# A change to a kernel

A Trainium2 kernel in raw Bass. Each change is traced through the code before it is run; then its result is given, and at the end why.

## The inputs

From the reference program:

~~~python
kernel_name = 'mk_flamingo_gated_d1_seqx_r8_5c1ed3'
~~~

The reference program's inputs, by name, type and shape:

~~~text
x: float32 [32, 128, 128]
ctx_1024: float32 [32, 128, 128]
mask_BxSxS2_bk1: bool [32, 128, 128]
g_xattn: float32 [1]
g_ffn: float32 [1]
L0_xattn_Wq: float32 [128, 128]
L0_xattn_bq: float32 [128]
L0_xattn_Wk: float32 [128, 128]
L0_xattn_bk: float32 [128]
L0_xattn_Wv: float32 [128, 128]
L0_xattn_bv: float32 [128]
L0_xattn_Wo: float32 [128, 128]
L0_xattn_bo: float32 [128]
L0_ffn_Wg: float32 [128, 8]
L0_ffn_bg: float32 [8]
L0_ffn_Wt: float32 [128, 1]
L0_ffn_bt: float32 [1]
L0_ffn_W1: float32 [8, 128, 512]
L0_ffn_b1: float32 [8, 512]
L0_ffn_W2: float32 [8, 512, 128]
L0_ffn_b2: float32 [8, 128]
~~~

## The kernel

This version passes the check below. Parts that the changes do not touch are left out, as marked.

~~~python
from contextlib import ExitStack
import concourse.bass as bass
from concourse import mybir
F32 = mybir.dt.float32
F32R = mybir.dt.float32r
BF16 = mybir.dt.bfloat16
U8 = mybir.dt.uint8
I32 = mybir.dt.int32
ALU = mybir.AluOpType
ACT = mybir.ActivationFunctionType
AX = mybir.AxisListType
P = 128
B, S, D = 32, 128, 128
H, HD = 16, 8
E, FF = 8, 512
TOK = B * S
GB = 2
GT = GB * S
NG = B // GB
SLABS, ROWS = 4, 4
# ... lines 21 to 28 left out
NGATE = E + 1
EPS = 1e-5
SCALE = float(HD) ** -0.5
# ... lines 32 to 43 stand in the diff
    n_nxt = len(order) - n_prv - n_cur
    at = present.index(what) + 1
    if cur is None and prv is None:
        return at
    if cur is None:
        return n_nxt * NG + n_cur * NG + n_prv * (NG - 1) + at
    if nxt is None:
        return n_nxt * NG + n_cur * (NG - 1) + n_prv * (NG - 2) + at
# ... lines 52 to 59 stand in the diff
    phase_b = ExitStack()
    with ctx:
        def sb(name, shape, dt, stack=ctx):
            return stack.enter_context(nc.sbuf_tensor(name, shape, dt))
        def sem(name):
            return ctx.enter_context(nc.semaphore(name))
        x_all = sb("x_all", [P, B, D], F32)
        x2_high = sb("x2_high", [P, TOK], F32R)
        x2_low = sb("x2_low", [P, TOK], F32R)
# ... lines 69 to 72 left out
        ident = sb("ident_sb", [P, P], F32)
        ident_b = sb("ident_b", [P, P], BF16)
        gates = sb("gates", [P, 2], F32)
        tanh_g = sb("tanh_g", [P, 2], F32)
        def sa(name, shape, dt):
            return sb(name, shape, dt, phase_a)
        k_masked = sa("k_masked", [P, SLABS, ROWS, GT], F32R)
        q_masked = sa("q_masked", [P, SLABS, ROWS, GT], F32R)
        k_stack = sa("k_stack", [P, SLABS, GT], F32R)
        q_stack = sa("q_stack", [P, SLABS, GT], F32R)
        k_cur = sa("k_cur", [P, SLABS, GT], F32R)
        probs = sa("probs", [P, 2, 8 * S], F32)
        v_pad = sa("v_pad", [P, GB, H, 32], F32)
        ctx_sb = sa("ctx_sb", [P, GB, D], F32)
        xn = sa("xn", [P, GB, D], F32)
        xT_high = sa("xT_high", [P, GT], F32R)
# ... lines 89 to 95 stand in the diff
        masked_ident = sa("masked_ident", [P, P], BF16)
        wqk_raw = probs[:, 0, 0:2 * SLABS * P]
        wv_raw = probs[:, 1, 0:P]
        wqk_high = sa("wqk_high", [P, 2 * SLABS * P], F32R)
        wqk_low = sa("wqk_low", [P, 2 * SLABS * P], F32R)
        wv_high = sa("wv_high", [P, P], F32R)
        wv_low = sa("wv_low", [P, P], F32R)
        wo_sb = sa("wo_sb", [P, P], F32)
        bqk = sa("bqk", [P, 2 * SLABS], F32)
        bqk_low = sa("bqk_low", [P, 2 * SLABS], F32)
        low_rows = sa("low_rows_sb", [P, 2 * SLABS], F32)
        bv_row = sa("bv_row", [P, P], F32)
        bo_row = sa("bo_row", [P, P], F32)
        bg_row = sa("bg_row", [P, NGATE], F32)
        wg_sb = sa("wg_sb", [P, NGATE], F32)
# ... lines 111 to 115 left out
        neg_max = sa("neg_max", [P, GB, H], F32)
        max_parts = sa("max_parts", [P, GB, 2 * H], F32R)
        maxT = sa("maxT", [2 * H, GT], F32R)
        headsT = sa("headsT", [P, GB, 2 * P], F32)
        sums_r = sa("sums_r", [P, GB * H], F32)
        merged = sa("merged", [P, GB * H, HD], F32)
        mergedT = sa("mergedT", [P, GT], F32)
        x_biased = sa("x_biased", [P, GB, D], F32)
# ... lines 124 to 126 left out
        x2n = sa("x2n", [P, GB, D], F32)
        x2T = sa("x2T_sb", [P, GT], F32)
        w_raw = sa("w_raw", [P, 512], F32)
        logits = sa("logits", [P, B, NGATE], F32)
# ... lines 131 to 145 left out
        weighted = sbb("weighted", [P, 2, BT], F32)
        yT = sbb("yT", [P, BT], F32)
        y_out = sbb("y_out", [P, TPB, D], F32)
# ... lines 149 to 156 stand in the diff
        ps_w = psum_b.enter_context(nc.psum_tensor("ps_w", [P, BT], F32))
        ps_t = psum_b.enter_context(nc.psum_tensor("ps_t", [P, TPB, D], F32))
        ps_y = psum_b.enter_context(nc.psum_tensor("ps_y", [P, 2, BT], F32))
        psum_b.close()
        psum_g = ExitStack()
        ps_wT = psum_g.enter_context(nc.psum_tensor("ps_wT", [P, 4, 1024], BF16))
        psum_g.close()
        x_in = sem("x_in")
        x_rest_in = sem("x_rest_in")
        waited = sem("waited")
        wts_in = sem("wts_in")
        ctx_in = sem("ctx_in")
# ... lines 169 to 171 left out
        const_pool = sem("const_pool")
# ... lines 173 to 178 left out
        ln1_done = sem("ln1_done")
        pad_done = sem("pad_done")
        xn_scaled = sem("xn_scaled")
# ... lines 182 to 189 stand in the diff
        pv_done = [sem("pv0_done"), sem("pv1_done")]
        headsT_done = sem("headsT_done")
        km_in = sem("km_in")
        kcur_in = sem("kcur_in")
        qm_in = sem("qm_in")
        max_in = sem("max_in")
        maxhigh_done = sem("maxhigh_done")
        max_done = sem("max_done")
        recip_done = sem("recip_done")
        merged_done = sem("merged_done")
        biased_done = sem("biased_done")
# ... lines 201 to 205 left out
        x2n_done = sem("x2n_done")
        x2T_done = sem("x2T_done")
        x2high_done = sem("x2high_done")
        x2low_done = sem("x2low_done")
# ... lines 210 to 231 left out
        block = ctx.enter_context(nc.Block())
        N_WTS = 14 * 16
        def settle(eng):
# ... lines 235 to 247 stand in the diff
            if not (isinstance(n, int) and n <= 0):
                eng.wait_ge(s, n)
        def fill_T(cur, b):
            return cur * (2 * GB) + (GB + b + 1)
        def fill_N(cur, b):
            return b + 1 if cur is None else cur * (2 * GB) + (2 * GB + b + 1)
        def natural_over(group):
            return group * (2 * GB) + GB
        def loop(eng, body):
# ... lines 257 to 273 left out
        def _(sp):
# ... lines 275 to 287 left out
            sp.dma_start(bo_row[:], a["bo"].partition_broadcast(P)).then_inc(wts_in, 16)
            sp.dma_start(wo_sb[:], a["woT"]).then_inc(wts_in, 16)
            sp.dma_start(wg_sb[:], a["wg"]).then_inc(wts_in, 16)
            sp.dma_start(bg_row[:], a["bg"].partition_broadcast(P)).then_inc(wts_in, 16)
# ... lines 292 to 294 left out
            sp.dma_start(x_all[:, GB:, :], a["x"][GB * S:, :].rearrange("(b p) d -> p b d", p=P)).then_inc(x_rest_in, 16)
            def body(prv, cur, nxt):
                it = (prv, cur, nxt)
# ... lines 298 to 309 stand in the diff
                        settle(sp)
                    else:
                        sp.wait_ge(pad_done, 2)
# ... lines 313 to 321 stand in the diff
                        settle(sp)
                    sp.dma_start(k_cur[:].bitcast(F32), k_stack[:].bitcast(F32)).then_inc(kcur_in, 16)
                    for r in range(ROWS):
                        rows = slice(32 * r, 32 * r + 24)
                        sp.dma_start(q_masked[rows, :, r, :].bitcast(F32), q_stack[rows, :, :].bitcast(F32)).then_inc(qm_in, 16)
                    dyn = prv is not None and not isinstance(prv, int)
                    ahead = cur + 2 if dyn else nxt + 1
                    at = bass.ds(ahead, 1) if dyn else ahead
                    misc_wait_full(sp, "ctxT", it)
                    settle(sp)
                    sp.dma_start(ctx_sb[:], ctx_v[at]).then_inc(ctx_in, 16)
# ... lines 333 to 346 left out
        def _(pool):
# ... lines 348 to 353 left out
            for n, (lo, hi) in enumerate(((0, GB), (GB, B))):
                pool.wait_ge(ln1_aggr, hi)
                nc.gpsimd.tensor_scalar(rstd[:, lo:hi], mean_var[:, lo:hi, 1], EPS, 1.0, ALU.add, ALU.mult).then_inc(ln1_pool, 1)
# ... lines 357 to 359 left out
                nc.gpsimd.tensor_tensor(shift[:, lo:hi], mean_var[:, lo:hi, 0], rstd[:, lo:hi], ALU.mult).then_inc(ln1_pool, 1)
                pool.wait_ge(ln1_pool, 4 * n + 3)
                nc.gpsimd.tensor_scalar(shift[:, lo:hi], shift[:, lo:hi], -1.0, 0.0, ALU.mult, ALU.add).then_inc(ln1_pool, 1)
                pool.wait_ge(ln1_pool, 4 * n + 4)
                if n == 0:
                    for b in range(GB):
                        nc.gpsimd.tensor_scalar(xn[:, b, :], x_all[:, b, :], rstd[:, b:b + 1], shift[:, b:b + 1],
                                                ALU.mult, ALU.add).then_inc(xn_done, 1)
                    pool.wait_ge(wts_in, N_WTS)
# ... lines 369 to 380 stand in the diff
                                                ALU.mult).then_inc(xn_scaled, 1)
                        pool.wait_ge(xn_scaled, cur + 1)
# ... lines 383 to 388 stand in the diff
                    nc.gpsimd.tensor_tensor(rstd2[:], rstd2[:], power[:, 0:GB], ALU.pow).then_inc(rstd2_done, 1)
                if nxt is not None:
                    if cur is not None:
                        pool.wait_ge(scores_full[1], natural_over(cur))
                        settle(pool)
# ... lines 394 to 403 stand in the diff
                    pool.wait_ge(wsplit_high, nxt + 1)
                    settle(pool)
                    nc.gpsimd.tensor_tensor(w_low[:, bass.ds(nxt, 1), :], w_raw[:],
                                            w_high[:, bass.ds(nxt, 1), :].bitcast(F32), ALU.subtract).then_inc(wsplit_done, 1)
                    if cur is not None:
# ... lines 409 to 414 stand in the diff
            pool.wait_ge(x2high_done, NG)
            nc.gpsimd.memset(expert_wT[:], 0.0).then_inc(wT_zeroed, 1)
            nc.gpsimd.dma_start(sel_words[:], a["sel"]).then_inc(sel_in, 16)
            pool.wait_ge(sel_in, 16)
            nc.gpsimd.tensor_copy(sel[:].rearrange("p e m -> p (e m)"), sel_words[:].bitcast(U8)).then_inc(sel_done, 1)
            def body_b(g):
                for e in range(1, E):
# ... lines 422 to 424 left out
                    nc.gpsimd.tensor_tensor(yT[:], yT[:], weighted[:, e % 2, :], ALU.add).then_inc(added, 1)
            loop_b(pool, body_b)
        @block.scalar
        def _(act):
            act.wait_ge(wts_in, N_WTS)
            nc.scalar.activation(tanh_g[:], gates[:], ACT.Tanh).then_inc(qk_w_done, 1)
            nc.scalar.activation(wqk_high[:, SLABS * P:], wqk_raw[:, SLABS * P:], ACT.Copy).then_inc(qk_w_done, 1)
            nc.scalar.activation(wqk_high[:, 0:SLABS * P], wqk_raw[:, 0:SLABS * P], ACT.Copy).then_inc(qk_w_done, 1)
            nc.scalar.activation(wv_high[:], wv_raw, ACT.Copy).then_inc(qk_w_done, 1)
            nc.scalar.activation(ident_b[:], ident[:], ACT.Copy).then_inc(const_act, 1)
            nc.scalar.activation(masked_ident[:], ident[:], ACT.Copy, scale=MASKED).then_inc(const_act, 1)
            def exp_half(cur, b, u):
                act.wait_ge(scores_full[u], fill_T(cur, b))
                wait_count(act, pv_done[u], cur * GB + b)
                nc.scalar.activation(probs[:, u, :], scores[:, 2 * u:2 * u + 2, :].rearrange("p a c -> p (a c)"),
# ... lines 440 to 476 stand in the diff
            nc.scalar.activation(g_thr[:], logits[:, :, E], ACT.Exp, scale=-1.0).then_inc(g_act, 1)
            act.wait_ge(wT_zeroed, 1)
            for q in range(4):
                act.wait_ge(g_full, q + 1)
                nc.scalar.activation(expert_wT[0:3 * E, 1024 * q:1024 * (q + 1)], ps_wT[0:3 * E, q, :], ACT.Copy).then_inc(g_copied, 1)
            wait_spare_loads(act)
            def body_b(g):
                for j in range(CH):
# ... lines 485 to 487 left out
                    nc.scalar.activation(h_sb[:, j % HBUF, :], ps_h[:, j % 4, :], ACT.Gelu_apprx_tanh,
                                         bias=b1_sb[:, j:j + 1]).then_inc(h_done, 1)
# ... lines 490 to 495 left out
        def _(dve):
            def ln1(lo, hi):
                for t in range(lo, hi):
                    nc.vector.bn_stats(stats[:, t, :], x_all[:, t, :]).then_inc(ln1_stats, 1)
                for t in range(lo, hi):
                    dve.wait_ge(ln1_stats, t + 1)
                    nc.vector.bn_aggr(mean_var[:, t, :], stats[:, t, :]).then_inc(ln1_aggr, 1)
# ... lines 503 to 505 left out
            ln1(0, GB)
            dve.wait_ge(wts_in, N_WTS)
            nc.vector.tensor_tensor(bqk_low[:], bqk[:], low_rows[:], ALU.mult).then_inc(bias_low_done, 1)
            dve.wait_ge(qk_w_done, 4)
            nc.vector.tensor_tensor(wqk_low[:], wqk_raw, wqk_high[:].bitcast(F32), ALU.subtract).then_inc(qk_w_done, 1)
            nc.vector.tensor_tensor(wv_low[:], wv_raw, wv_high[:].bitcast(F32), ALU.subtract).then_inc(qk_w_done, 1)
            def max_half(cur, b, u):
                dve.wait_ge(scores_full[u], fill_N(cur, b))
                nc.vector.tensor_reduce(neg_max[:, b, 8 * u:8 * u + 8],
                                        scores[:, 2 * u:2 * u + 2, :].rearrange("p a (r k) -> p (a r) k", k=S),
# ... lines 516 to 549 stand in the diff
                        settle(dve)
                        t = bass.ds(prv * GB + b, 1)
# ... lines 552 to 599 stand in the diff
                    settle(dve)
                    nc.vector.bn_aggr(mean_var2[:, b, :], stats2[:, b, :]).then_inc(aggr2_done, 1)
                dve.wait_ge(aggr2_done, prv * GB + GB)
                nc.vector.tensor_scalar(rstd2[:], mean_var2[:, :, 1], EPS, None, ALU.add).then_inc(var2_done, 1)
            loop(dve, body)
            steps = [0]
            def step(ins):
                steps[0] += 1
                ins.then_inc(g_dve, 1)
                dve.wait_ge(g_dve, steps[0])
            wide = [P, B, E]
# ... lines 611 to 649 left out
            def body_b(g):
                def high(j):
                    dve.wait_ge(h_done, g * CH + (j + 1))
                    wait_count(dve, w2_done, g * CH + (j - HBUF + 1))
                    V.tensor_copy(h_high[:, j % HBUF, :], h_sb[:, j % HBUF, :]).then_inc(high2_done, 1)
# ... lines 655 to 659 left out
                for j in range(CH):
                    if j + 1 < CH:
                        high(j + 1)
                    low(j)
                    if j == 2 and not (isinstance(g, int) and g == 0):
# ... lines 665 to 671 left out
        @block.tensor
        def _(pe):
# ... lines 674 to 773 stand in the diff
                    dst = scores[:, s, :].rearrange("p (r q) -> p r q", r=ROWS)
                    mm(dst, k_cur[:, s, b * S:(b + 1) * S], q_masked[:, s, :, b * S:(b + 1) * S], start=True, stop=False)
                    ins = mm(dst, mask_cur[:, b, :], masked_ident[:].unsqueeze(1).to_broadcast([P, ROWS, P]),
                             start=False, stop=True)
# ... lines 778 to 807 stand in the diff
            pe.wait_ge(g_dve, 20)
            for q in range(4):
                for k in range(8):
                    ins = nc.tensor.transpose(ps_wT[0:3 * E, q, k * P:(k + 1) * P], w_parts[:, 8 * q + k, :], ident_b[:])
                ins.then_inc(g_full, 1)
# ... lines 813 to 815 left out
            pe.wait_ge(x2low_done, NG)
            pe.wait_ge(x2high_done, NG)
            def second(g, j):
# ... lines 819 to 823 left out
                dst = ps_y[:, e % 2, :]
                cols = slice(f * P, (f + 1) * P)
# ... lines 826 to 828 left out
            def untranspose(g):
                pe.wait_ge(added, (g + 1) * (E - 1))
                wait_count(pe, t_read, g)
                for t in range(TPB):
                    ins = nc.tensor.transpose(ps_t[:, t, :], yT[:, t * P:(t + 1) * P], ident[:])
                ins.then_inc(t_full, 1)
            def body_b(g):
                for j in range(CH):
# ... lines 837 to 839 left out
                    cols = slice(f * P, (f + 1) * P)
# ... lines 841 to 855 left out
def kernel(**inputs):
# ... lines 857 to 860 left out
    def stack(w, axis_last):
        w = w.reshape(SLABS, ROWS, HD, axis_last)
        out = np.zeros((SLABS, ROWS, COMBOS, HD, axis_last), w.dtype)
        for c in range(3):
            out[:, :, c] = w
# ... lines 866 to 872 stand in the diff
    sel = np.zeros((P, E, P), np.uint8)
    for e in range(E):
        for j in range(3):
            sel[E * j + e, e, :] = 1
    w2 = v["L0_ffn_W2"].reshape(E, FC, P, D).transpose(0, 2, 1, 3).reshape(E, P, FC * D)
    arrays = {
        "x": v["x"].reshape(TOK, D),
        "ctx": v["ctx_1024"].reshape(TOK, D),
        "mask": v["mask_BxSxS2_bk1"].view(np.int32),
        "wqk": np.concatenate([stack(v["L0_xattn_Wq"], D).T, stack(v["L0_xattn_Wk"], D).T], 1),
        "bqk": np.concatenate([bk.reshape(SLABS, P), bq.reshape(SLABS, P)], 0).T,
# ... lines 884 to 909 left out
~~~

## The check

Each version is built for the chip and then run in the instruction-level simulator with its race detector on. The run must end, and the outputs must be finite and agree with the reference within bounds. A version can fail by a data race, a semaphore race, a deadlock, NaN or inf, wrong values, a read of memory that it has not written, or a refusal by the build. The simulator fills memory that was never written with NaN and refuses most reads of bytes that still belong to an earlier tile.

## Change 1, to the kernel above

~~~diff
--- before.py
+++ after.py
@@ -32,12 +32,16 @@
 MASKED = -(2.0 ** 126)
 MAX_THRESHOLD = 0.125
 NW = 2 * E
-BANK0 = ["xT", "p0", "p2", "p3", "p5", "p7", "heads"]
-BANK1 = ["ctxT", "p1", "max", "p4", "p6", "v", "merged", "wo", "x2T", "gate"]
+BANKS = [["max", "p23", "x2T", "gate", "merged"],
+         ["ctxT", "p01", "p67", "heads"],
+         ["xT", "p45", "v", "wo"]]
 OF_CUR = {"max", "heads", "merged", "wo"}
 OF_PRV = {"x2T", "gate"}
-def fills(order, what, it):
+def bank_of(what):
+    return [what in order for order in BANKS].index(True)
+def fills(what, it):
     prv, cur, nxt = it
+    order = BANKS[bank_of(what)]
     present = [w for w in order if (prv if w in OF_PRV else cur if w in OF_CUR else nxt) is not None]
     n_prv = sum(w in OF_PRV for w in order)
     n_cur = sum(w in OF_CUR for w in order)
@@ -52,8 +56,6 @@
     if prv is None:
         return n_nxt + at
     return cur * len(order) + (n_nxt - n_prv + at)
-def bank_of(what):
-    return 0 if what in BANK0 else 1
 def gated_block(nc, a):
     ctx = ExitStack()
     phase_a = ExitStack()
@@ -89,7 +91,7 @@
         xT_low = sa("xT_low", [P, GT], F32R)
         ctxT_high = sa("ctxT_high", [P, GT], F32R)
         ctxT_low = sa("ctxT_low", [P, GT], F32R)
-        part = sa("part", [P, 2, GT], F32R)
+        part = sa("part", [P, 4, GT], F32R)
         mask_words = sa("mask_words", [P, GB, S // 4], I32)
         mask_nxt = sa("mask_nxt", [P, GB, S], BF16)
         mask_cur = sa("mask_cur", [P, GB, S], BF16)
@@ -149,8 +151,8 @@
         phase_b.close()
         psum_a = ExitStack()
         scores = psum_a.enter_context(nc.psum_tensor("scores", [P, 4, 512], F32))
-        misc = psum_a.enter_context(nc.psum_tensor("misc", [P, 2, 512], F32))
-        heads = psum_a.enter_context(nc.psum_tensor("heads", [P, GB, 512], F32))
+        misc = psum_a.enter_context(nc.psum_tensor("misc", [P, 3, 512], F32))
+        heads = psum_a.enter_context(nc.psum_tensor("heads", [P, GB, 256], F32))
         psum_a.close()
         psum_b = ExitStack()
         ps_h = psum_b.enter_context(nc.psum_tensor("ps_h", [P, 4, BT], F32))
@@ -182,8 +184,8 @@
         xn_done = sem("xn_done")
         high_done = sem("high_done")
         part_done = sem("part_done")
-        misc_full = [sem("misc0_full"), sem("misc1_full")]
-        misc_read = [sem("misc0_read"), sem("misc1_read")]
+        misc_full = [sem("misc0_full"), sem("misc1_full"), sem("misc2_full")]
+        misc_read = [sem("misc0_read"), sem("misc1_read"), sem("misc2_read")]
         scores_full = [sem("scores0_full"), sem("scores1_full")]
         scores_read = [sem("scores0_read"), sem("scores1_read")]
         probs_done = [sem("probs0_done"), sem("probs1_done")]
@@ -235,13 +237,13 @@
             eng.sem_inc(waited, 1)
         def misc_wait_full(eng, what, it):
             k = bank_of(what)
-            eng.wait_ge(misc_full[k], fills([BANK0, BANK1][k], what, it))
+            eng.wait_ge(misc_full[k], fills(what, it))
         def misc_wait_read(eng, what, it):
             k = bank_of(what)
-            eng.wait_ge(misc_read[k], fills([BANK0, BANK1][k], what, it))
+            eng.wait_ge(misc_read[k], fills(what, it))
         def misc_wait_free(eng, what, it):
             k = bank_of(what)
-            n = fills([BANK0, BANK1][k], what, it)
+            n = fills(what, it)
             if not (isinstance(n, int) and n == 1):
                 eng.wait_ge(misc_read[k], n - 1)
         def wait_count(eng, s, n):
@@ -298,12 +300,13 @@
                 if cur is not None:
                     misc_wait_read(sp, "max", it)
                     settle(sp)
-                    for r in range(ROWS):
-                        for j in range(2):
-                            sp.dma_start(q_masked[32 * r + 24 + j:32 * r + 25 + j, :, r, :].bitcast(F32),
-                                         maxT[H * j + SLABS * r:H * j + SLABS * r + SLABS, :].bitcast(F32)).then_inc(max_in, 16)
-                if nxt is not None:
-                    misc_wait_read(sp, "p3", it)
+                    for j in range(2):
+                        sp.dma_start(q_masked[24 + j:25 + j, :, :, :].rearrange("p s r q -> p (s r) q").bitcast(F32),
+                                     maxT[H * j:H * j + H, :].bitcast(F32)).then_inc(max_in, 16)
+                if nxt is not None:
+                    misc_wait_read(sp, "p01", it)
+                    settle(sp)
+                    misc_wait_read(sp, "p23", it)
                     settle(sp)
                     if cur is not None:
                         sp.wait_ge(scores_full[1], natural_over(cur))
@@ -313,9 +316,9 @@
                     for r in range(ROWS):
                         rows = slice(32 * r, 32 * r + 32)
                         sp.dma_start(k_masked[rows, :, r, :].bitcast(F32), k_stack[rows, :, :].bitcast(F32)).then_inc(km_in, 16)
-                    misc_wait_read(sp, "p6", it)
+                    misc_wait_read(sp, "p45", it)
                     settle(sp)
-                    misc_wait_read(sp, "p7", it)
+                    misc_wait_read(sp, "p67", it)
                     settle(sp)
                     if cur is not None:
                         sp.wait_ge(scores_full[1], fill_T(cur, GB - 1))
@@ -369,12 +372,11 @@
                     pool.wait_ge(qk_w_done, 1)
                     nc.gpsimd.tensor_scalar(bo_row[:], bo_row[:], tanh_g[:, 0:1], 0.0, ALU.mult, ALU.add).then_inc(const_pool, 1)
             def body(prv, cur, nxt):
-                it = (prv, cur, nxt)
                 if nxt is not None:
                     if cur is not None:
                         last = {None: (None, None, 0), 0: (None, 0, 1)}.get(prv if prv is None or isinstance(prv, int) else "x")
-                        n = fills(BANK0, "xT", last) if last else (cur - 1) * len(BANK0) + fills(BANK0, "xT", (0, 0, 0))
-                        pool.wait_ge(misc_full[0], n)
+                        k = bank_of("xT")
+                        pool.wait_ge(misc_full[k], fills("xT", last) if last else (cur - 1) * len(BANKS[k]) + fills("xT", (0, 0, 0)))
                         settle(pool)
                         ts = bass.ds(cur * GB + GB, GB)
                         nc.gpsimd.tensor_tensor(xn[:], x_all[:, ts, :], rstd[:, ts].unsqueeze(2).to_broadcast([P, GB, D]),
@@ -383,6 +385,12 @@
                         settle(pool)
                         nc.gpsimd.tensor_tensor(xn[:], xn[:], shift[:, ts].unsqueeze(2).to_broadcast([P, GB, D]),
                                                 ALU.add).then_inc(xn_done, GB)
+                if cur is not None:
+                    if not (isinstance(cur, int) and cur == 0):
+                        pool.wait_ge(misc_read[2], fills("xT" if nxt is not None else "wo", (prv, cur, nxt)) - 1)
+                        settle(pool)
+                    nc.gpsimd.tensor_tensor(x_biased[:], x_all[:, bass.ds(cur * GB, GB), :],
+                                            bo_row[:].unsqueeze(1).to_broadcast([P, GB, D]), ALU.add).then_inc(biased_done, 1)
                 if prv is not None:
                     pool.wait_ge(var2_done, prv + 1)
                     settle(pool)
@@ -394,10 +402,6 @@
                     pool.wait_ge(mask_in, 16 * nxt + 16)
                     settle(pool)
                     nc.gpsimd.tensor_copy(mask_nxt[:], mask_words[:].bitcast(U8)).then_inc(masknxt_done, 1)
-                if cur is not None:
-                    nc.gpsimd.tensor_tensor(x_biased[:], x_all[:, bass.ds(cur * GB, GB), :],
-                                            bo_row[:].unsqueeze(1).to_broadcast([P, GB, D]), ALU.add).then_inc(biased_done, 1)
-                if nxt is not None:
                     pool.wait_ge(w_in, 16 * nxt + 16)
                     settle(pool)
                     nc.gpsimd.tensor_copy(w_high[:, bass.ds(nxt, 1), :], w_raw[:]).then_inc(wsplit_high, 1)
@@ -409,6 +413,11 @@
                         pool.wait_ge(scores_full[1], fill_T(cur, GB - 1))
                         settle(pool)
                     nc.gpsimd.tensor_copy(mask_cur[:], mask_words[:].bitcast(U8)).then_inc(maskcur_done, 1)
+                if prv is not None:
+                    pool.wait_ge(x2high_done, prv + 1)
+                    settle(pool)
+                    nc.gpsimd.tensor_tensor(x2_low[:, bass.ds(prv * GT, GT)], x2T[:],
+                                            x2_high[:, bass.ds(prv * GT, GT)].bitcast(F32), ALU.subtract).then_inc(x2low_done, 1)
             pool.wait_ge(const_pool, 5)
             loop(pool, body)
             wait_spare_loads(pool)
@@ -440,37 +449,53 @@
                                      ACT.Exp, scale=SCALE).then_inc(scores_read[u], 1)
             def body(prv, cur, nxt):
                 it = (prv, cur, nxt)
-                if nxt is not None:
-                    misc_wait_full(act, "xT", it)
-                    nc.scalar.activation(xT_high[:], misc[:, 0, 0:GT], ACT.Copy).then_inc(high_done, 1)
-                    misc_wait_full(act, "ctxT", it)
-                    nc.scalar.activation(ctxT_high[:], misc[:, 1, 0:GT], ACT.Copy).then_inc(high_done, 1)
+                def high(dst, what):
+                    misc_wait_full(act, what, it)
+                    nc.scalar.activation(dst[:], misc[:, bank_of(what), 0:GT], ACT.Copy).then_inc(high_done, 1)
+                def parts(i):
+                    what = f"p{i}{i + 1}"
+                    misc_wait_full(act, what, it)
+                    if i >= SLABS:
+                        misc_wait_read(act, f"p{i - 4}{i - 3}", it)
+                    for k in range(2):
+                        nc.scalar.activation(part[:, (i + k) % 4, :], misc[:, bank_of(what), k * GT:(k + 1) * GT], ACT.Identity,
+                                             scale=low_rows[:, i + k:i + k + 1],
+                                             bias=bqk_low[:, i + k:i + k + 1]).then_inc(part_done, 1)
+                if nxt is not None:
+                    high(ctxT_high, "ctxT")
+                if cur is not None:
+                    misc_wait_full(act, "max", it)
+                    wait_count(act, max_in, cur * 32)
+                    nc.scalar.activation(maxT[:], misc[0:2 * H, bank_of("max"), 0:GT], ACT.Copy).then_inc(misc_read[0], 1)
+                if nxt is not None:
+                    high(xT_high, "xT")
                     if cur is None:
                         act.wait_ge(bias_low_done, 1)
-                for i in range(2 * SLABS):
-                    if i == SLABS - 1 and cur is not None:
-                        misc_wait_full(act, "max", it)
-                        wait_count(act, max_in, cur * (2 * ROWS * 16))
-                        nc.scalar.activation(maxT[:], misc[0:2 * H, 1, 0:GT], ACT.Copy).then_inc(misc_read[1], 1)
-                    if nxt is not None:
-                        misc_wait_full(act, f"p{i}", it)
-                        nc.scalar.activation(part[:, i % 2, :], misc[:, bank_of(f"p{i}"), 0:GT], ACT.Identity,
-                                             scale=low_rows[:, i:i + 1], bias=bqk_low[:, i:i + 1]).then_inc(part_done, 1)
-                if cur is not None:
-                    for b in range(GB):
-                        for u in range(2):
-                            exp_half(cur, b, u)
-                    for b in range(GB):
-                        act.wait_ge(pv_done[1], cur * GB + (b + 1))
-                        nc.scalar.activation(headsT[:, b, :], heads[:, b, 0:2 * P], ACT.Copy).then_inc(headsT_done, 1)
-                    misc_wait_full(act, "merged", it)
-                    nc.scalar.activation(mergedT[:], misc[:, 1, 0:GT], ACT.Copy).then_inc(misc_read[1], 1)
+                    parts(0)
+                    parts(2)
+                if cur is not None:
+                    exp_half(cur, 0, 0)
+                if nxt is not None:
+                    parts(4)
+                if cur is not None:
+                    exp_half(cur, 0, 1)
+                if nxt is not None:
+                    parts(6)
+                if cur is not None:
+                    exp_half(cur, 1, 0)
+                    exp_half(cur, 1, 1)
                 if prv is not None:
                     misc_wait_full(act, "x2T", it)
                     wait_count(act, x2low_done, prv)
-                    nc.scalar.activation(x2T[:], misc[:, 1, 0:GT], ACT.Copy).then_inc(misc_read[1], 1)
+                    nc.scalar.activation(x2T[:], misc[:, bank_of("x2T"), 0:GT], ACT.Copy).then_inc(misc_read[0], 1)
+                if prv is not None:
                     misc_wait_read(act, "x2T", it)
                     nc.scalar.activation(x2_high[:, bass.ds(prv * GT, GT)], x2T[:], ACT.Copy).then_inc(x2high_done, 1)
+                if cur is not None:
+                    act.wait_ge(pv_done[1], cur * GB + GB)
+                    nc.scalar.activation(headsT[:], heads[:], ACT.Copy).then_inc(headsT_done, 1)
+                    misc_wait_full(act, "merged", it)
+                    nc.scalar.activation(mergedT[:], misc[:, bank_of("merged"), 0:GT], ACT.Copy).then_inc(misc_read[0], 1)
             loop(act, body)
             act.wait_ge(g_dve, 2)
             nc.scalar.activation(g_exp[:], g_exp[:], ACT.Exp).then_inc(g_act, 1)
@@ -516,34 +541,33 @@
                                         AX.X, ALU.max, negate=True).then_inc(scores_read[u], 1)
             def body(prv, cur, nxt):
                 it = (prv, cur, nxt)
-                if nxt is not None:
-                    misc_wait_full(dve, "xT", it)
+                def stacks(i):
+                    k = bank_of(f"p{i}{i + 1}")
+                    dve.wait_ge(part_done, nxt * (2 * SLABS) + (i + 2))
+                    for j in (i, i + 1):
+                        dst = (k_stack if j < SLABS else q_stack)[:, j % SLABS, :]
+                        ins = nc.vector.scalar_tensor_tensor(dst, misc[:, k, (j - i) * GT:(j - i + 1) * GT], bqk[:, j:j + 1],
+                                                             part[:, j % 4, :].bitcast(F32), ALU.add, ALU.subtract)
+                    ins.then_inc(misc_read[k], 1)
+                if nxt is not None:
+                    misc_wait_full(dve, "ctxT", it)
                     dve.wait_ge(high_done, 2 * nxt + 1)
-                    nc.vector.tensor_tensor(xT_low[:], misc[:, 0, 0:GT], xT_high[:].bitcast(F32), ALU.subtract).then_inc(misc_read[0], 1)
+                    nc.vector.tensor_tensor(ctxT_low[:], misc[:, bank_of("ctxT"), 0:GT], ctxT_high[:].bitcast(F32), ALU.subtract).then_inc(misc_read[1], 1)
                     dve.wait_ge(high_done, 2 * nxt + 2)
-                    nc.vector.tensor_tensor(ctxT_low[:], misc[:, 1, 0:GT], ctxT_high[:].bitcast(F32), ALU.subtract).then_inc(misc_read[1], 1)
+                    nc.vector.tensor_tensor(xT_low[:], misc[:, bank_of("xT"), 0:GT], xT_high[:].bitcast(F32), ALU.subtract).then_inc(misc_read[2], 1)
                 if prv is not None:
+                    if nxt is None:
+                        dve.wait_ge(misc_read[2], fills("wo", (NG - 2, NG - 1, None)) - (1 if cur is not None else 0))
                     for b in range(GB):
                         nc.vector.bn_stats(stats2[:, b, :], x_all[:, bass.ds(prv * GB + b, 1), :].rearrange("p b d -> p (b d)")).then_inc(stats2_done, 1)
+                    second_norm_var(prv)
                 if nxt is not None:
                     wait_count(dve, km_in, nxt * (ROWS * 16))
                     wait_count(dve, kcur_in, nxt * 16)
                     wait_count(dve, qm_in, nxt * (ROWS * 16))
-                    for i in range(2 * SLABS):
-                        dve.wait_ge(part_done, nxt * (2 * SLABS) + (i + 1))
-                        dst = (k_stack if i < SLABS else q_stack)[:, i % SLABS, :]
-                        k = bank_of(f"p{i}")
-                        nc.vector.scalar_tensor_tensor(dst, misc[:, k, 0:GT], bqk[:, i:i + 1],
-                                                       part[:, i % 2, :].bitcast(F32), ALU.add, ALU.subtract).then_inc(misc_read[k], 1)
-                        if i == SLABS - 1 and prv is not None:
-                            second_norm_var(prv)
-                elif prv is not None:
-                    second_norm_var(prv)
-                if nxt is not None:
-                    if cur is None:
-                        dve.wait_ge(x_rest_in, 16)
-                        ln1(GB, B)
-                        dve.wait_ge(const_pool, 4)
+                    stacks(0)
+                    stacks(2)
+                    stacks(4)
                 if prv is not None:
                     for b in range(GB):
                         dve.wait_ge(rstd2_done, prv + 1)
@@ -552,48 +576,49 @@
                         nc.vector.tensor_scalar(x2n[:, b, :], x_all[:, t, :].rearrange("p b d -> p (b d)"),
                                                 mean_var2[:, b, 0:1], rstd2[:, b:b + 1], ALU.subtract, ALU.mult).then_inc(x2n_done, 1)
                 if nxt is not None:
+                    stacks(6)
+                    if cur is None:
+                        dve.wait_ge(x_rest_in, 16)
+                        ln1(GB, B)
+                        dve.wait_ge(const_pool, 4)
+                if prv is not None:
+                    misc_wait_full(dve, "gate", it)
+                    nc.vector.tensor_tensor(logits[:, bass.ds(prv * GB, GB), :],
+                                            misc[:, bank_of("gate"), 0:GB * NGATE].rearrange("p (b e) -> p b e", e=NGATE),
+                                            bg_row[:].unsqueeze(1).to_broadcast([P, GB, NGATE]), ALU.add).then_inc(misc_read[0], 1)
+                if nxt is not None:
+                    max_half(cur, 0, 0)
                     misc_wait_full(dve, "v", it)
                     if cur is not None:
                         dve.wait_ge(pv_done[1], cur * GB + GB)
                     for b in range(GB):
                         dst = bass.AP(v_pad, b * H * 32, [[GB * H * 32, P], [64, H // 2], [48, 2], [1, HD]])
-                        ins = nc.vector.tensor_tensor(dst, misc[:, 1, b * D:(b + 1) * D].rearrange("p (h o d) -> p h o d", o=2, d=HD),
+                        ins = nc.vector.tensor_tensor(dst, misc[:, bank_of("v"), b * D:(b + 1) * D].rearrange("p (h o d) -> p h o d", o=2, d=HD),
                                                       bv_row[:].rearrange("p (h o d) -> p h o d", o=2, d=HD), ALU.add)
-                    ins.then_inc(misc_read[1], 1)
-                    max_half(cur, 0, 0)
+                    ins.then_inc(misc_read[2], 1)
                     max_half(cur, 0, 1)
                 if cur is not None:
                     misc_wait_full(dve, "heads", it)
-                    hv = misc[:, 0, :].rearrange("p (bh c) -> p bh c", c=16)
+                    hv = misc[:, bank_of("heads"), :].rearrange("p (bh c) -> p bh c", c=16)
                     nc.vector.reciprocal(sums_r[:].unsqueeze(2), hv[:, :, 8:9]).then_inc(recip_done, 1)
                     dve.wait_ge(recip_done, cur + 1)
                     nc.vector.tensor_tensor(merged[:], hv[:, :, 0:HD], sums_r[:].unsqueeze(2).to_broadcast([P, GB * H, HD]),
-                                            ALU.mult).then_inc(misc_read[0], 1)
+                                            ALU.mult).then_inc(misc_read[1], 1)
                 if nxt is not None:
                     max_half(cur, 1, 0)
                 if cur is not None:
                     misc_wait_full(dve, "wo", it)
                     dve.wait_ge(biased_done, cur + 1)
                     nc.vector.scalar_tensor_tensor(x_all[:, bass.ds(cur * GB, GB), :].rearrange("p b d -> p (b d)"),
-                                                   misc[:, 1, 0:GT], tanh_g[:, 0:1], x_biased[:].rearrange("p b d -> p (b d)"),
-                                                   ALU.mult, ALU.add).then_inc(misc_read[1], 1)
+                                                   misc[:, bank_of("wo"), 0:GT], tanh_g[:, 0:1], x_biased[:].rearrange("p b d -> p (b d)"),
+                                                   ALU.mult, ALU.add).then_inc(misc_read[2], 1)
                 if nxt is not None:
                     max_half(cur, 1, 1)
-                    src = neg_max[:].rearrange("p b (s r) -> p b s r", r=ROWS)
-                    mp = max_parts[:].rearrange("p b (j r s) -> p b j s r", j=2, r=ROWS)
                     for u in range(2):
                         dve.wait_ge(scores_read[u], fill_N(cur, GB - 1))
-                    nc.vector.tensor_copy(mp[:, :, 0], src).then_inc(maxhigh_done, 1)
+                    nc.vector.tensor_copy(max_parts[:, :, 0:H], neg_max[:]).then_inc(maxhigh_done, 1)
                     dve.wait_ge(maxhigh_done, nxt + 1)
-                    nc.vector.tensor_tensor(mp[:, :, 1], src, mp[:, :, 0].bitcast(F32), ALU.subtract).then_inc(max_done, 1)
-                if prv is not None:
-                    dve.wait_ge(x2high_done, prv + 1)
-                    nc.vector.tensor_tensor(x2_low[:, bass.ds(prv * GT, GT)], x2T[:],
-                                            x2_high[:, bass.ds(prv * GT, GT)].bitcast(F32), ALU.subtract).then_inc(x2low_done, 1)
-                    misc_wait_full(dve, "gate", it)
-                    nc.vector.tensor_tensor(logits[:, bass.ds(prv * GB, GB), :],
-                                            misc[:, 1, 0:GB * NGATE].rearrange("p (b e) -> p b e", e=NGATE),
-                                            bg_row[:].unsqueeze(1).to_broadcast([P, GB, NGATE]), ALU.add).then_inc(misc_read[1], 1)
+                    nc.vector.tensor_tensor(max_parts[:, :, H:2 * H], neg_max[:], max_parts[:, :, 0:H].bitcast(F32), ALU.subtract).then_inc(max_done, 1)
             def second_norm_var(prv):
                 for b in range(GB):
                     dve.wait_ge(stats2_done, prv * GB + (b + 1))
@@ -674,100 +699,102 @@
             mm = nc.tensor.matmul
             def body(prv, cur, nxt):
                 it = (prv, cur, nxt)
-                if nxt is not None:
+                def turn(what, src, rows=P):
+                    k = bank_of(what)
+                    misc_wait_free(pe, what, it)
+                    for b in range(GB):
+                        ins = nc.tensor.transpose(misc[0:rows, k, b * S:(b + 1) * S], src(b), ident[:])
+                    ins.then_inc(misc_full[k], 1)
+                def project(i):
+                    what = f"p{i}{i + 1}"
+                    k = bank_of(what)
+                    misc_wait_free(pe, what, it)
+                    src_h, src_l = (ctxT_high, ctxT_low) if i < SLABS else (xT_high, xT_low)
+                    for j in (i, i + 1):
+                        at = (j + SLABS) % (2 * SLABS) * P
+                        cols = slice(at, at + P)
+                        dst = misc[:, k, (j - i) * GT:(j - i + 1) * GT]
+                        mm(dst, wqk_high[:, cols], src_h[:], start=True, stop=False)
+                        mm(dst, wqk_high[:, cols], src_l[:], start=False, stop=False)
+                        ins = mm(dst, wqk_low[:, cols], src_h[:], start=False, stop=True)
+                    ins.then_inc(misc_full[k], 1)
+                if nxt is not None:
+                    pe.wait_ge(ctx_in, nxt * 16 + 16)
+                    turn("ctxT", lambda b: ctx_sb[:, b, :])
                     pe.wait_ge(xn_done, nxt * GB + GB)
-                    misc_wait_free(pe, "xT", it)
-                    for b in range(GB):
-                        ins = nc.tensor.transpose(misc[:, 0, b * S:(b + 1) * S], xn[:, b, :], ident[:])
-                    ins.then_inc(misc_full[0], 1)
-                    pe.wait_ge(ctx_in, nxt * 16 + 16)
-                    misc_wait_free(pe, "ctxT", it)
-                    for b in range(GB):
-                        ins = nc.tensor.transpose(misc[:, 1, b * S:(b + 1) * S], ctx_sb[:, b, :], ident[:])
-                    ins.then_inc(misc_full[1], 1)
+                    turn("xT", lambda b: xn[:, b, :])
                     if cur is None:
                         pe.wait_ge(qk_w_done, 6)
-                for i in range(2 * SLABS):
-                    if i == SLABS - 1 and cur is not None:
-                        pe.wait_ge(max_done, cur + 1)
-                        misc_wait_free(pe, "max", it)
-                        for b in range(GB):
-                            ins = nc.tensor.transpose(misc[0:2 * H, 1, b * S:(b + 1) * S], max_parts[:, b, :].bitcast(F32), ident[:])
-                        ins.then_inc(misc_full[1], 1)
-                    if nxt is not None:
-                        if i == 0:
-                            misc_wait_read(pe, "ctxT", it)
-                        if i == SLABS:
-                            misc_wait_read(pe, "xT", it)
-                        misc_wait_free(pe, f"p{i}", it)
-                        src_h, src_l = (ctxT_high, ctxT_low) if i < SLABS else (xT_high, xT_low)
-                        cols = slice(((i + SLABS) % (2 * SLABS)) * P, ((i + SLABS) % (2 * SLABS) + 1) * P)
-                        k = bank_of(f"p{i}")
-                        dst = misc[:, k, 0:GT]
-                        mm(dst, wqk_high[:, cols], src_h[:], start=True, stop=False)
-                        mm(dst, wqk_high[:, cols], src_l[:], start=False, stop=False)
-                        mm(dst, wqk_low[:, cols], src_h[:], start=False, stop=True).then_inc(misc_full[k], 1)
+                if cur is not None:
+                    pe.wait_ge(max_done, cur + 1)
+                    turn("max", lambda b: max_parts[:, b, :].bitcast(F32), 2 * H)
+                if nxt is not None:
+                    misc_wait_read(pe, "ctxT", it)
+                    project(0)
+                    project(2)
+                    misc_wait_read(pe, "xT", it)
+                    project(4)
                 if cur is not None:
                     pe.wait_ge(kcur_in, cur * 16 + 16)
                     pe.wait_ge(qm_in, cur * (ROWS * 16) + ROWS * 16)
-                    pe.wait_ge(max_in, cur * (2 * ROWS * 16) + 2 * ROWS * 16)
+                    pe.wait_ge(max_in, cur * 32 + 32)
                     pe.wait_ge(maskcur_done, cur + 1)
                     transposed(cur, 0, 0)
                     transposed(cur, 0, 1)
+                if nxt is not None:
+                    project(6)
+                if cur is not None:
                     transposed(cur, 1, 0)
                     values(cur, 0, 0)
                     transposed(cur, 1, 1)
                     values(cur, 0, 1)
+                if prv is not None:
+                    pe.wait_ge(x2n_done, prv * GB + GB)
+                    turn("x2T", lambda b: x2n[:, b, :])
                 if nxt is not None:
                     misc_wait_free(pe, "v", it)
                     for b in range(GB):
-                        dst = misc[:, 1, b * D:(b + 1) * D]
+                        dst = misc[:, bank_of("v"), b * D:(b + 1) * D]
                         h_, l_ = ctxT_high[:, b * S:(b + 1) * S], ctxT_low[:, b * S:(b + 1) * S]
                         mm(dst, h_, wv_high[:], start=True, stop=False)
                         mm(dst, l_, wv_high[:], start=False, stop=False)
                         ins = mm(dst, h_, wv_low[:], start=False, stop=True)
-                    ins.then_inc(misc_full[1], 1)
+                    ins.then_inc(misc_full[2], 1)
                 if cur is not None:
                     values(cur, 1, 0)
+                if nxt is not None:
+                    natural(it, 0, 0)
+                if cur is not None:
                     values(cur, 1, 1)
-                if nxt is not None:
-                    natural(it, 0)
-                if cur is not None:
-                    pe.wait_ge(headsT_done, cur * GB + GB)
+                if prv is not None:
+                    misc_wait_read(pe, "x2T", it)
+                    misc_wait_free(pe, "gate", it)
+                    for b in range(GB):
+                        ins = mm(misc[:, bank_of("gate"), b * NGATE:(b + 1) * NGATE], x2T[:, b * S:(b + 1) * S], wg_sb[:], start=True, stop=True)
+                    ins.then_inc(misc_full[0], 1)
+                if nxt is not None:
+                    natural(it, 0, 1)
+                if cur is not None:
                     misc_wait_free(pe, "heads", it)
+                    pe.wait_ge(headsT_done, cur + 1)
                     for b in range(GB):
                         for k in range(2):
-                            ins = nc.tensor.transpose(misc[:, 0, (2 * b + k) * P:(2 * b + k + 1) * P],
+                            ins = nc.tensor.transpose(misc[:, bank_of("heads"), (2 * b + k) * P:(2 * b + k + 1) * P],
                                                       headsT[:, b, k * P:(k + 1) * P], ident[:])
-                    ins.then_inc(misc_full[0], 1)
+                    ins.then_inc(misc_full[1], 1)
                 if nxt is not None:
                     natural(it, 1, 0)
                 if cur is not None:
                     misc_wait_read(pe, "heads", it)
-                    misc_wait_free(pe, "merged", it)
-                    for b in range(GB):
-                        ins = nc.tensor.transpose(misc[:, 1, b * S:(b + 1) * S],
-                                                  merged[:, b * H:(b + 1) * H, :].rearrange("p h d -> p (h d)"), ident[:])
-                    ins.then_inc(misc_full[1], 1)
+                    turn("merged", lambda b: merged[:, b * H:(b + 1) * H, :].rearrange("p h d -> p (h d)"))
                 if nxt is not None:
                     natural(it, 1, 1)
                 if cur is not None:
                     misc_wait_read(pe, "merged", it)
                     misc_wait_free(pe, "wo", it)
                     for b in range(GB):
-                        ins = mm(misc[:, 1, b * D:(b + 1) * D], mergedT[:, b * S:(b + 1) * S], wo_sb[:], start=True, stop=True)
-                    ins.then_inc(misc_full[1], 1)
-                if prv is not None:
-                    pe.wait_ge(x2n_done, prv * GB + GB)
-                    misc_wait_free(pe, "x2T", it)
-                    for b in range(GB):
-                        ins = nc.tensor.transpose(misc[:, 1, b * S:(b + 1) * S], x2n[:, b, :], ident[:])
-                    ins.then_inc(misc_full[1], 1)
-                    misc_wait_read(pe, "x2T", it)
-                    misc_wait_free(pe, "gate", it)
-                    for b in range(GB):
-                        ins = mm(misc[:, 1, b * NGATE:(b + 1) * NGATE], x2T[:, b * S:(b + 1) * S], wg_sb[:], start=True, stop=True)
-                    ins.then_inc(misc_full[1], 1)
+                        ins = mm(misc[:, bank_of("wo"), b * D:(b + 1) * D], mergedT[:, b * S:(b + 1) * S], wo_sb[:], start=True, stop=True)
+                    ins.then_inc(misc_full[2], 1)
             def transposed(cur, b, u):
                 pe.wait_ge(scores_read[u], fill_T(cur, b) - 1)
                 for s in (2 * u, 2 * u + 1):
@@ -778,30 +805,27 @@
                 ins.then_inc(scores_full[u], 1)
             def values(cur, b, k):
                 pe.wait_ge(scores_read[k], fill_T(cur, b))
-                if k == 0:
-                    wait_count(pe, headsT_done, (cur - 1) * GB + (b + 1))
+                if b == 0 and k == 0:
+                    wait_count(pe, headsT_done, cur)
                 for o in range(2):
                     for t in range(4):
                         hh = 2 * t + o
                         ins = mm(heads[32 * t:32 * t + 32, b, k * P:(k + 1) * P], v_pad[:, b, 8 * k + hh, :],
                                  probs[:, k, hh * S:(hh + 1) * S], start=(o == 0), stop=(o == 1))
                 ins.then_inc(pv_done[k], 1)
-            def natural(it, b, half=None):
+            def natural(it, b, u):
                 prv, cur, nxt = it
-                if b == 0:
+                if b == 0 and u == 0:
                     pe.wait_ge(km_in, nxt * (ROWS * 16) + ROWS * 16)
-                    misc_wait_read(pe, "p7", it)
-                    misc_wait_read(pe, "p6", it)
+                    misc_wait_read(pe, "p45", it)
+                    misc_wait_read(pe, "p67", it)
                     pe.wait_ge(masknxt_done, nxt + 1)
-                for s in range(SLABS) if half is None else (2 * half, 2 * half + 1):
-                    u = s // 2
-                    if s % 2 == 0:
-                        wait_count(pe, scores_read[u], fill_N(cur, b) - 1)
+                wait_count(pe, scores_read[u], fill_N(cur, b) - 1)
+                for s in (2 * u, 2 * u + 1):
                     dst = scores[:, s, :].rearrange("p (r k) -> p r k", r=ROWS)
                     mm(dst, q_stack[:, s, b * S:(b + 1) * S], k_masked[:, s, :, b * S:(b + 1) * S], start=True, stop=False)
                     ins = mm(dst, masked_ident[:], mask_nxt[:, b, :].unsqueeze(1).to_broadcast([P, ROWS, S]), start=False, stop=True)
-                    if s % 2:
-                        ins.then_inc(scores_full[u], 1)
+                ins.then_inc(scores_full[u], 1)
             pe.wait_ge(wts_in, N_WTS)
             pe.wait_ge(const_act, 2)
             loop(pe, body)
@@ -866,7 +890,7 @@
         return out.reshape(SLABS * P, axis_last)
     bq = stack(v["L0_xattn_bq"].reshape(D, 1), 1).reshape(SLABS, ROWS, COMBOS, HD)
     bk = stack(v["L0_xattn_bk"].reshape(D, 1), 1).reshape(SLABS, ROWS, COMBOS, HD)
-    bk[:, :, 3, 0:2] = 1.0
+    bk[:, 0, 3, 0:2] = 1.0
     low = np.zeros((2, SLABS, ROWS, COMBOS, HD), np.float32)
     low[0, :, :, 1] = 1.0
     low[1, :, :, 2] = 1.0
~~~

### Trace

1. The hunks in order.
 - `BANKS` replaces `BANK0`/`BANK1`, and `fills` looks up its own order.
 - `part` becomes [P,4,GT], 2 KiB larger.
 - `misc` gets 3 banks, `heads` becomes [P,2,256], and `misc_full`/`misc_read` get a third semaphore.
 - SP: two max DMAs into `q_masked` rows 24 and 25, plus waits on pairs p01, p23, p45, p67.
 - Pool: the xn wait moves to bank 2, `x_biased` moves earlier with its own wait, and `x2_low` arrives from DVE.
 - ACT: `high`, `parts`, a new exp order, and one `headsT` copy.
 - DVE: `stacks`, early `second_norm_var`, early gate, and plain head order in `max_parts`.
 - PE: `turn`, `project`, a new order, `headsT_done` counted once a group, and `natural` by half.
 - Host: `bk[:, 0, 3, 0:2] = 1.0`.

2. PSUM space. `scores` takes 4 banks, `misc` 3, and `heads` 2·256·4 = 2048 bytes, one bank. The total is 8. A project pair fills 2·256 fp32, one whole bank, and each matmul has N = 256.

3. SBUF space, in bytes. Permanent: `x_all`, `x2_high` and `x2_low` come to 49152. `w_high` and `w_low` at 16·512·4 each come to 65536 if shaped as their use suggests, and the identities and gates to about 784. The printed phase A tensors come to about 91880 with the larger `part`. The sum is about 207350 against about 212,800. The unseen statistics tensors look like 1 to 2 KiB, but their declarations are left out. It appears to fit.

4. Do PE fills follow `BANKS`? Bank 0 on PE: max, project(2), x2T, gate, merged. Bank 1: ctxT, project(0), project(6), heads. Bank 2: xT, project(4), v, wo. All three match the lists.
 - Middle trip, cur = 5, bank 0: earlier fills are 1·6 + 2·5 + 2·4 = 24. The formula gives 5·5 + (1−2+at) = 24 + at.
 - First trip: at.
 - Trip (None,0,1), bank 2: 3 + at.
 - Trip (14,15,None), bank 0: 16 + 30 + 28 + at.
 - Last trip: 16 + 32 + 30 + at.
 Each agrees with the history.

5. Does each fill get one read increment? Bank 0: max by ACT, p23 by DVE once (`ins.then_inc` after both halves), x2T by ACT, gate by DVE, merged by ACT. Bank 1: ctxT, p01, p67, heads, all DVE. Bank 2: xT, p45, v, wo, all DVE. Every fill passes `misc_wait_free`, so increments from ACT and DVE on `misc_read[0]` are chained through PE and cannot stand in for one another.

6. Could ACT and DVE meet in one misc bank? `ctxT_low` waits for `high_done` 2·nxt+1, and ACT now copies ctxT first. `xT_low` waits for 2·nxt+2. `stacks(i)` waits for `part_done` nxt·8+i+2, after both ACT reads. No collision.

7. `part` slots. parts(4) reuses slots 0 and 1 after the read of p01, and parts(6) reuses 2 and 3 after p23. In the next trip parts(0) overwrites what p45 left. ACT has passed xT full, whose fill waited for the previous wo read (in trip (None,0,1) the v read), later in bank 2 than p45. parts(2) overwrites p67's slots, and the ctxT fill waited for the heads read that follows p67 (in trip (None,0,1) for the p67 read itself). Ordered.

8. Two b values share the `heads` bank. The Trainium skill's PSUM page says `first_mm` clears bits over the bank × quadrant. Does a start break an open group? In `values` each quadrant t opens at o=0 and closes at o=1, with no other start in that quadrant between, and finished data is not cleared. ACT reads all of it after `pv_done[1]` ≥ 2·cur+2, the last value fill. The next overwrite waits for `headsT_done` ≥ cur. With one increment a group both counts fit.

9. Max rows. `neg_max` has index 4s+r, so maxT row 16j+4s+r goes to `q_masked[24+j, s, r, :]`. "(s r)" is contiguous, and 16·256 elements match on both sides. Ones of k now sit only at row 0, combo 3, partitions 24 and 25 of every slab, so each r block gains high + low exactly once. The q DMA writes partitions 32r to 32r+23, disjoint. In `natural`, the ones meet combo 3 of q, which `stack` fills only for c < 3. `max_in` gains 32 a trip, and ACT waits for cur·32, PE for cur·32+32. Overwriting rows 24 and 25 follows the max read, after PE has finished last trip's `transposed`.

10. Does the k DMA see full stacks? p01 and p23 are on different semaphores, and SP waits for both before `k_masked`. p45 and p67 are waited for before the q copies and before the first `natural`. DVE waits for `km_in`, `kcur_in` and `qm_in` before rewriting.

11. `x_biased` moved. The overwrite must follow DVE's wo of cur−1. With nxt the wait is fills("xT")−1, the previous trip's last bank 2 fill, which is wo. For (14,15,None) it is fills("wo")−1 = 48+15, again wo of group 14. Its x_all slice is untouched before DVE's `biased_done` wait. The xn wait gives 1, then 4, then 4·cur, each the xT number of the trip before.

12. DVE reads its own x_all at `bn_stats`. The Trainium skill says the DRAIN does not make such a read safe. In a middle trip `high_done` 2·nxt+2 implies xT full, and that fill waited for the wo read of prv. Without nxt there is an explicit wait: 48+16−1 in trip (14,15,None), then 48+16. Both name wo of prv.

13. `x2_low` on Pool. It waits for `x2high_done` prv+1, and ACT's next x2T overwrite waits for `x2low_done` prv. All operands are SBUF, legal for GpSimd. `w_low` already has that form. DVE no longer waits for x2high after its last trip. Whether its gating temporaries share bytes with x2T lies in left-out allocations. logits is in phase A and stays live then, which suggests they do not, but this stays open.

14. Cycles in a middle trip.
 - PE: ctxT, xT, max, p01, p23, p45, T00, T01, p67, T10, values 00, T11, values 01, x2T, v, values 10, N00, values 11, gate, N01, heads, N10, merged, N11, wo.
 - ACT: ctxT, max, xT, parts 0, 2, exp00, parts 4, exp01, parts 6, exp10, exp11, x2T, headsT, merged.
 - exp10 needs values 00, and exp11 needs values 01; both precede. T10 needs exp00.
 - DVE between stacks(4) and stacks(6) needs `rstd2_done`; Pool needs only `var2_done` and older events.
 - DVE's gate wait needs x2T read, after exp11, then the PE gate, which does not need max_half. N10 needs max 00, after gate and available. The heads read follows max 01, whose N01 precedes heads on PE. merged needs the gate read. wo needs the v and merged reads.
 No cycle. The first trip reaches ln1(GB,B) after stacks(6), none of which needs Pool's loop.

15. Other reuse. `v_pad` waits for `pv_done[1]` 2·cur+2. `max_parts` is rewritten after this trip's merged chain, so PE's max turn is over, and the second write waits for `maxhigh_done`. x2n is rewritten after PE's earlier turn, implied by the previous trip's gate full.

16. Weighing. No fault follows from printed lines. The riskiest new access is Pool's read of `x2T` for `x2_low`, closed inside the loop by `wait_count(act, x2low_done, prv)`. After the loop it leans on unseen allocations, and the SBUF margin on unseen sizes. The forecast is a pass, with a tail race as the main doubt.

Verdict before the run: it passes the check (chance of passing: 80 in 100).

### Result

The version passed the check.

## Why change 1 passed

A near version failed with a data race:

~~~text
PsumBankConflict: PSUM bank conflict (core 0): DVE READ(misc) and the earlier Activation READ(misc) both use PSUM bank 5, partitions 0-31, and nothing orders them: the earlier instruction is Activation instruction #10 and engine DVE is only synchronized with Activation instructions through #9.
Prior Instruction I-571 : ACT Activation out=[dt.float32r@part_set+256:[[1024, 128], [1, 256]]] in=[dt.float32@misc_set+768:[[1536, 128], [1, 256]], dt.float32@bqk_low_set+1:[[8, 128], [1, 1]], dt.float32@low_rows_sb_set+1:[[8, 128], [1, 1]], 0] func=ActivationFunctionType.Identity  update:S[part_done]++1
[cut]
~~~

From that version to this one (the hunks that bear on the fault; 5 others are left out):

~~~diff
--- before.py
+++ after.py
@@ -544,6 +544,6 @@
                 def stacks(i):
                     k = bank_of(f"p{i}{i + 1}")
+                    dve.wait_ge(part_done, nxt * (2 * SLABS) + (i + 2))
                     for j in (i, i + 1):
-                        dve.wait_ge(part_done, nxt * (2 * SLABS) + (j + 1))
                         dst = (k_stack if j < SLABS else q_stack)[:, j % SLABS, :]
                         ins = nc.vector.scalar_tensor_tensor(dst, misc[:, k, (j - i) * GT:(j - i + 1) * GT], bqk[:, j:j + 1],
~~~

The easiest place to break is the paired projection. `project` now puts two 256-column results in one `misc` bank, ACT's `parts` reads them one after the other, and DVE's `stacks` reads the same halves. The halves are disjoint, but the PSUM skill page counts a collision by bank and quadrant, reads against reads included. The message applies the same rule.

The near version waited inside the loop with `dve.wait_ge(part_done, nxt * (2 * SLABS) + (j + 1))`. After the first `part_done` of a pair, DVE could read the first half while ACT read the second. The message shows this pair. ACT's read is `misc_set+768`, that is 512 + 256, the second half of `misc` bank 1, with `bqk_low_set+1`, so it is p01 with k = 1. PSUM bank 5 is the four `scores` banks plus one. DVE was synchronized only through #9, and that read is #10.

The passing version waits once before both reads, `dve.wait_ge(part_done, nxt * (2 * SLABS) + (i + 2))`, so both ACT reads are complete. The way back is closed too: `ins.then_inc(misc_read[k], 1)` comes after DVE's second half, and PE refills the bank only after `misc_wait_free`.

On a chip. No chip run of this version is shown, and a pass in the simulator leaves that open.

The trace in hindsight. The forecast was right, and step 6 decided it: "`stacks(i)` waits for `part_done` nxt·8+i+2, after both ACT reads". It closed the near version's fault in one line, without saying that disjoint halves of a bank still collide.

Step 3 is slightly off: "come to about 91880" recounts to 91944, so its total is 207416 rather than 207350. The fit stands.

Steps 3 and 13 rested on left-out allocations: statistics sizes, and whether DVE's gating temporaries share bytes with `x2T`. The pass settles the fit in the build, and shows that the race detector met no unordered overlap there.

To carry over. When a change packs two results into the same quadrants of one PSUM bank that two engines read, check that each read by one engine is ordered against all of the other engine's reads there, not just those of its own half.
